# A change to a kernel

A Trainium2 kernel in raw Bass. Each change is traced through the code before it is run; then its result is given, and at the end why.

## The inputs

From the reference program:

~~~python
kernel_name = 'mk_decoder_postln_d1_seqx_r4_9a6dfa'
~~~

The reference program's inputs, by name, type and shape:

~~~text
x: float32 [16, 256, 512]
ctx_2048: float32 [16, 256, 512]
L0_attn_Wq: float32 [512, 512]
L0_attn_bq: float32 [512]
L0_attn_Bq: float32 [16, 512]
L0_attn_Aq: float32 [512, 16]
L0_attn_Wk: float32 [512, 512]
L0_attn_bk: float32 [512]
L0_attn_Bk: float32 [16, 512]
L0_attn_Ak: float32 [512, 16]
L0_attn_Wv: float32 [512, 512]
L0_attn_bv: float32 [512]
L0_attn_Bv: float32 [16, 512]
L0_attn_Av: float32 [512, 16]
L0_attn_Wo: float32 [512, 512]
L0_attn_bo: float32 [512]
L0_attn_Bo: float32 [16, 512]
L0_attn_Ao: float32 [512, 16]
L0_xattn_decay: float32 [1, 16, 1]
L0_ffn_w1: float32 [2048, 512]
L0_ffn_b1: float32 [2048]
L0_ffn_ln_g: float32 [2048]
L0_ffn_ln_b: float32 [2048]
L0_ffn_w2: float32 [512, 2048]
L0_ffn_b2: float32 [512]
~~~

## The kernel

This version passes the check below. Parts that the changes do not touch are left out, as marked.

~~~python
from contextlib import ExitStack
import numpy as np
import concourse.bass as bass
from concourse import mybir
F32 = mybir.dt.float32
F32R = mybir.dt.float32r
BF16 = mybir.dt.bfloat16
FP8 = mybir.dt.float8e4
ACT = mybir.ActivationFunctionType
ALU = mybir.AluOpType
AX_X = mybir.AxisListType.X
P = 128
NB = 16
T = 256
NT = T // P
D = 512
KC = D // P
HEADS = 16
HD = D // HEADS
GH = P // HD
NG = HEADS // GH
RANK = 16
LORA_SCALE = 8.0 / RANK
SM_SCALE = float(HD) ** -0.5
INNER = 2048
FC = INNER // P
FW = 512
NF = INNER // FW
EPS = 1e-5
QMAX = 127.0
SCAN_SCALE = 2.0 ** -48
SCAN_EPS = EPS * SCAN_SCALE * SCAN_SCALE
STATE_MAX = 1e16
VAR_LIMIT = float(np.finfo(np.float32).max) / D * SCAN_SCALE * SCAN_SCALE
ROUND = 12582912.0
NPART = 3
NROW = NPART * NPART
NROWS = 3
LAST_LAG = 3
def decoder_kernel(nc, x, xT, ctxT, W, L, bq, bk, bv, bo, decay, w1T, b1, ln_g, ln_b, w2T, b2, out):
    b1_scratch = nc.dram_tensor("b1_scratch", (NPART, INNER), BF16, kind="Internal").ap()
    with ExitStack() as ctx:
        def sb(name, shape, dt):
            return ctx.enter_context(nc.sbuf_tensor(name, shape, dt))
        w_hi = {n: sb(f"w{n}_hi", [P, KC, D], F32R) for n in "qkvo"}
        w_lo = {n: sb(f"w{n}_lo", [P, KC, D], F32R) for n in "qkvo"}
        w1 = sb("w1", [P, KC, INNER], FP8)
        w2 = sb("w2", [P, FC, D], FP8)
        g_tile = sb("g_tile", [P, INNER], F32)
# ... lines 50 to 58 left out
        neg_half = sb("neg_half", [P, NT], F32)
        neg_round = sb("neg_round", [P, 1], F32)
# ... lines 61 to 68 left out
        v_sb = [sb(f"v_sb{i}", [P, NT, D], F32) for i in range(2)]
# ... lines 70 to 77 left out
        probs = sb("probs", [P, NT, GH, T], F32)
# ... lines 79 to 84 left out
        mean_var = sb("mean_var", [P, 3, NT, 2], F32)
# ... lines 86 to 90 left out
        xq = sb("xq", [P, NT, D + P], BF16)
        xqT = sb("xqT", [P, NT, KC + 1, P], BF16)
        h = [sb(f"h{i}", [P, INNER], F32) for i in range(2 * NT)]
        hqT = sb("hqT", [P, FC, P], BF16)
        junk = sb("junk", [P, INNER], BF16)
        fz = sb("fz", [P, NT, 12], F32)
        fs = sb("fs", [P, NT, 8], F32)
        wave = ctx.enter_context(nc.psum_tensor("wave", [P, GH, FW], F32))
        bank = [wave[:, i, :] for i in range(GH)]
        bank += [ctx.enter_context(nc.psum_tensor(f"bank{i}", [P, FW], F32))[:, :] for i in range(GH, 8)]
        sems = {}
        def sem(name):
            sems[name] = ctx.enter_context(nc.semaphore(name))
            return sems[name]
# ... lines 105 to 121 left out
        u_ffw = [sem(f"u_ffw{i}") for i in range(2 * NT)]
        u_abs = sem("u_abs")
        u_tot = sem("u_tot")
        u_scale = sem("u_scale")
        u_mul = sem("u_mul")
        u_tern = sem("u_tern")
        PE, AC, DV, PO, SP = "pe", "act", "dve", "pool", "sp"
        table = [
            (PE, "shifted_ready", 4), (PE, "scores_ready", 4), (PE, "qk_ready", 4), (PE, "v_ready", 2),
            (PE, "shiftT_ready", 4), (PE, "pv_ready", 4), (PE, "o_ready", 2), (PE, "rT_ready", 2),
            (PE, "f_ready", 8), (PE, "y_ready", 2),
            (AC, "probs_ready", 8), (AC, "v_stored", 2), (AC, "x_hi", 1), (AC, "qk_hi", 8),
            (AC, "shiftT_stored", 4),
# ... lines 135 to 148 left out
        S = {n: sem(n) for _, n, _ in table}
        def wait(eng, name, b, k):
            if b * per[name] + k > 0:
                eng.wait_ge(S[name], b * per[name] + k)
        def alive(j, lag):
            return 0 <= j - lag < NB
        def batches(body):
            for j in range(NB + LAST_LAG):
                body(j)
        def h_of(b, q):
            return h[NT * (b % 2) + q]
        def half_rows(b, q):
            t = h_of(b, q)[:, :].bitcast(BF16)
            return t.rearrange("p (i k) -> p i k", i=2)[:, :, 0:INNER // 2]
        def rows_of(b):
            return rows[b % NROWS]
        users = [("y", 0, 3, "ln3", 1), ("o", 0, 1, "ln1", 1), ("o", 1, 1, "ln1", 4), ("y", 1, 3, "ln3", 4),
                 ("r", 0, 1, "ln2", 1), ("r", 1, 1, "ln2", 4), ("v", 0, -1, "v_stored", 1),
                 ("v", 1, -1, "v_stored", 2)]
        users += [("f", u, 1, "silu_done", u + 1) for u in range(8)]
        bank_no = {u[:2]: 6 + i % 2 for i, u in enumerate(users)}
        def bank_of(name, index):
            return bank[bank_no[name, index]]
        X_MAX, X_AX, X_INV, X_SC, X_MUL, X_DEQ, X_IDEQ, X_R1, X_R2, X_VR, X_MS, X_RMS = range(12)
        R_VE, R_STD, R_USED, R_NB = range(4)
        Z_MAX, Z_AX, Z_INV, Z_SC, Z_MUL, Z_DEQ, Z_RMS = range(7)
        H_SUM, H_NMEAN, H_VS, H_VE, H_RSTD, H_NB, H_ZSS, H_ZMS = range(8)
        def lora(m):
            return (*rows, ctx_sb)[m][:, :, :].rearrange("p a b -> p (a b)")[:, 0:P + D]
        staged = {n: h[i][:, :] for i, n in enumerate("qkvo")}
        def flat(t):
            return t.rearrange("p a b -> p (a b)")
        def merge_bank(m, kc):
            return bank[(4 if m == 1 else 0) + kc]
        block = ctx.enter_context(nc.Block())
        @block.sync
        def _(sp):
# ... lines 186 to 226 left out
            def load_rows(b):
                wait(sp, "out_stored", b - NROWS, 32)
                sp.dma_start(rows_of(b)[:, :, :],
                             x[b].rearrange("(q p) d -> p q d", p=P)).then_inc(S["x_loaded"], 16)
            def store_out(b, q):
                wait(sp, "norm3", b, q + 1)
                sp.dma_start(out[b, q * P:(q + 1) * P, :], rows_of(b)[:, q, :]).then_inc(S["out_stored"], 16)
            def transpose_x(b):
                wait(sp, "xq_stored", b, 1)
                wait(sp, "x_quant", b, 14)
                wait(sp, "f_ready", b - 1, 8)
                sp.dma_start_transpose(out=xqT[:, :, :, :].rearrange("p q k t -> p (q k) t"),
                                       in_=flat(xq[:, :, :])).then_inc(S["xqT_loaded"], 16)
            def transpose_z(b, q):
                wait(sp, "zq_stored", b, q + 1)
                wait(sp, "y_ready", b - 1 + q, 2 - q)
                for i in range(2):
                    sp.dma_start_transpose(out=hqT[:, 8 * i:8 * (i + 1), :],
                                           in_=half_rows(b, q)[:, i, :]).then_inc(S["hqT_loaded"], 16)
# ... lines 246 to 270 left out
                    if alive(j, 1):
                        transpose_x(j - 1)
                    if alive(j, 2):
                        transpose_z(j - 2, 0)
                    if alive(j, 0):
                        load_rows(j)
            batches(body)
            wait(sp, "out_stored", NB - 1, 32)
        @block.gpsimd
        def _(po):
            po.memset(b1_rows[:, :], 0.0).then_inc(u_zero, 1)
            po.memset(flat(xq[:, :, :]), 0.0).then_inc(u_zero, 1)
            po.memset(ident[:, :], 0.0).then_inc(u_pool, 1)
            po.memset(ones[:, :], 1.0).then_inc(u_pool, 1)
            po.memset(neg_half[:, :], -0.5).then_inc(u_pool, 1)
            po.memset(neg_round[:, :], -ROUND).then_inc(u_pool, 1)
            po.wait_ge(u_pool, 1)
            po.affine_select(out=ident[:, :], in_=ident[:, :], compare_op=ALU.not_equal, fill=1.0, base=0,
# ... lines 289 to 295 left out
            def x_lo(b):
                wait(po, "x_hi", b, 1)
                wait(po, "qk_ready", b - 1, 4)
                wait(po, "v_ready", b - 1, 2)
                po.tensor_tensor(flat(xT_lo[:, :, :]), flat(xT_in[:, :, :]), flat(xT_hi[:, :, :].bitcast(F32)),
                                 ALU.subtract).then_inc(S["x_lo"], 1)
            def attn_split(b, c):
                wait(po, "attn_done", b, c + 1)
                if c == 0:
                    wait(po, "o_ready", b - 1, 2)
                po.tensor_scalar(attn_hi[:, c, :], attn[:, :], 1.0, 0.0, ALU.mult,
                                 ALU.add).then_inc(S["attn_split"], 1)
                wait(po, "attn_split", b, 2 * c + 1)
                po.tensor_tensor(attn_lo[:, c, :], attn[:, :], attn_hi[:, c, :].bitcast(F32),
                                 ALU.subtract).then_inc(S["attn_split"], 1)
            def inverse_std1(b):
                r = rstd[:, 0, :, :]
                wait(po, "ln1", b, 6)
                po.tensor_scalar(r[:, R_VE, :], mean_var[:, 0, :, 1], 1.0, EPS, ALU.mult,
                                 ALU.add).then_inc(S["rstd1"], 1)
                wait(po, "rstd1", b, 1)
                po.tensor_tensor(r[:, R_USED, :], r[:, R_VE, :], neg_half[:, :], ALU.pow).then_inc(S["rstd1"], 1)
                wait(po, "rstd1", b, 2)
                for q in range(NT):
                    last = po.tensor_scalar(r[:, R_NB, q:q + 1], mean_var[:, 0, q, 0:1], r[:, R_USED, q:q + 1],
                                            -1.0, ALU.mult, ALU.mult)
                last.then_inc(S["rstd1"], 1)
            def inverse_std2(b):
# ... lines 324 to 327 left out
                wait(po, "rstd2", b, 1)
                po.tensor_tensor(r[:, R_STD, :], r[:, R_VE, :], neg_half[:, :], ALU.pow).then_inc(S["rstd2"], 1)
                wait(po, "rstd2", b, 2)
                for q in range(NT):
                    last = po.tensor_scalar(r[:, R_USED, q:q + 1], var[:, q:q + 1], VAR_LIMIT,
                                            r[:, R_STD, q:q + 1], ALU.is_le, ALU.mult)
                last.then_inc(S["rstd2"], 1)
                wait(po, "rstd2", b, 3)
                for q in range(NT):
                    last = po.tensor_scalar(r[:, R_NB, q:q + 1], mean_var[:, 1, q, 0:1], r[:, R_USED, q:q + 1],
                                            -1.0, ALU.mult, ALU.mult)
                last.then_inc(S["rstd2"], 1)
            def inverse_std3(b, q):
                r = rstd[:, 2, :, q:q + 1]
                wait(po, "ln3", b, 3 * (q + 1))
                po.tensor_scalar(r[:, R_VE, :], mean_var[:, 2, q, 1:2], 1.0, EPS, ALU.mult,
                                 ALU.add).then_inc(S["rstd3"], 1)
                wait(po, "rstd3", b, 3 * q + 1)
                po.tensor_tensor(r[:, R_USED, :], r[:, R_VE, :], neg_half[:, 0:1], ALU.pow).then_inc(S["rstd3"], 1)
                wait(po, "rstd3", b, 3 * q + 2)
                po.tensor_scalar(r[:, R_NB, :], mean_var[:, 2, q, 0:1], r[:, R_USED, :], -1.0, ALU.mult,
                                 ALU.mult).then_inc(S["rstd3"], 1)
            def res1(b):
                wait(po, "x_loaded", b, 16)
                for q in range(NT):
                    po.tensor_tensor(rows_of(b)[:, q, :], rows_of(b)[:, q, :], bo_tile[:, :],
                                     ALU.add).then_inc(S["res1"], 1)
            def res2(b):
                for q in range(NT):
                    wait(po, "x_quant", b, 6 + q)
                    po.tensor_tensor(rows_of(b)[:, q, :], rows_of(b)[:, q, :], b2_tile[:, :],
                                     ALU.add).then_inc(S["res2"], 1)
            def x_rms(b):
                r = rstd[:, 1, R_USED, :]
                wait(po, "rstd2", b, 3)
                wait(po, "x_quant", b - 1, 5)
                po.tensor_tensor(qx[:, X_VR, :], mean_var[:, 1, :, 1], r, ALU.mult).then_inc(S["x_rms"], 1)
                wait(po, "x_rms", b, 1)
                po.tensor_tensor(qx[:, X_MS, :], qx[:, X_VR, :], r, ALU.mult).then_inc(S["x_rms"], 1)
                wait(po, "x_rms", b, 2)
                po.tensor_scalar(qx[:, X_VR, :], qx[:, X_MS, :], 1.0, EPS, ALU.mult,
                                 ALU.add).then_inc(S["x_rms"], 1)
                wait(po, "x_rms", b, 3)
                po.tensor_tensor(qx[:, X_RMS, :], qx[:, X_VR, :], neg_half[:, :], ALU.pow).then_inc(S["x_rms"], 1)
            def neg_mean(b, q):
                wait(po, "gelu_done", b, q + 1)
                po.tensor_scalar(fs[:, q, H_NMEAN:H_NMEAN + 1], fs[:, q, H_SUM:H_SUM + 1], -1.0 / INNER, 0.0,
                                 ALU.mult, ALU.add).then_inc(S["h_stat"], 1)
            def h_rstd(b, q):
                f = fs[:, q, :]
                wait(po, "h_var", b, q + 1)
                po.tensor_scalar(f[:, H_VE:H_VE + 1], f[:, H_VS:H_VS + 1], 1.0 / INNER, EPS, ALU.mult,
                                 ALU.add).then_inc(S["h_stat"], 1)
                wait(po, "h_stat", b, 3 + 3 * q)
                po.tensor_tensor(f[:, H_RSTD:H_RSTD + 1], f[:, H_VE:H_VE + 1], neg_half[:, 0:1],
                                 ALU.pow).then_inc(S["h_stat"], 1)
                wait(po, "h_stat", b, 4 + 3 * q)
                po.tensor_tensor(f[:, H_NB:H_NB + 1], f[:, H_NMEAN:H_NMEAN + 1], f[:, H_RSTD:H_RSTD + 1],
                                 ALU.mult).then_inc(S["h_stat"], 1)
            def g_mul(b, q):
                wait(po, "h_normed", b, q + 1)
                po.tensor_tensor(h_of(b, q)[:, :], h_of(b, q)[:, :], g_tile[:, :], ALU.mult).then_inc(S["g_mul"], 1)
            def z_rms(b, q):
                f = fs[:, q, :]
                wait(po, "z_squared", b, q + 1)
                wait(po, "z_quant", b - 1, 6 * q + 4)
                po.tensor_scalar(f[:, H_ZMS:H_ZMS + 1], f[:, H_ZSS:H_ZSS + 1], 1.0 / INNER, EPS, ALU.mult,
                                 ALU.add).then_inc(S["z_rms"], 1)
                wait(po, "z_rms", b, 2 * q + 1)
                po.tensor_tensor(fz[:, q, Z_RMS:Z_RMS + 1], f[:, H_ZMS:H_ZMS + 1], neg_half[:, 0:1],
                                 ALU.pow).then_inc(S["z_rms"], 1)
            po.wait_ge(u_pool, 9)
            x_lo(0)
            for m, n in ((2, "v"), (3, "o")):
                po.wait_ge(u_hi, m + 1)
                po.tensor_tensor(flat(w_lo[n][:, :, :]), staged[n], flat(w_hi[n][:, :, :].bitcast(F32)),
# ... lines 404 to 439 left out
                if alive(j, 1):
                    res2(j - 1)
                if alive(j, 2):
                    z_rms(j - 2, 1)
                if alive(j, 0):
                    attn_split(j, 3)
            batches(body)
        @block.scalar
        def _(ac):
            def weight_hi(m, n):
                ac.wait_ge(u_merged, KC * (m + 1))
                ac.activation(flat(w_hi[n][:, :, :]), staged[n], ACT.Identity).then_inc(u_hi, 1)
            def probs_of(b, c):
                wait(ac, "shifted_ready", b, c + 1)
                wait(ac, "pv_ready", b, c)
                for kt in range(NT):
                    ac.activation(probs[:, kt, :, :], wave[:, :, kt * T:(kt + 1) * T], ACT.Exp,
                                  scale=SM_SCALE).then_inc(S["probs_ready"], 1)
            def x_hi(b):
                wait(ac, "xT_loaded", b, 16)
                wait(ac, "qk_ready", b - 1, 4)
                wait(ac, "v_ready", b - 1, 2)
                ac.activation(flat(xT_hi[:, :, :]), flat(xT_in[:, :, :]), ACT.Identity).then_inc(S["x_hi"], 1)
            def qk_hi(b, c):
                wait(ac, "qk_ready", b, c + 1)
                wait(ac, "shifted_ready", b, c - 1)
                for i in range(2):
                    ac.activation(qk_parts[c % 2][:, 1 + i, :], bank[5][:, i * T:(i + 1) * T], ACT.Identity,
                                  bias=bias_qk[:, i, c:c + 1]).then_inc(S["qk_hi"], 1)
            def shiftT(b, c):
                wait(ac, "shiftT_ready", b, c + 1)
                wait(ac, "shifted_ready", b, c)
                ac.activation(shift_rows[:, :], bank[0][:, 0:T], ACT.Identity).then_inc(S["shiftT_stored"], 1)
            def v_store(b, q):
                wait(ac, "pv_ready", b - 2, 4)
                wait(ac, "v_ready", b, q + 1)
                ac.activation(v_sb[b % 2][:, q, :], bank_of("v", q), ACT.Identity).then_inc(S["v_stored"], 1)
            def ctx_square(b):
                wait(ac, "ctx_loaded", b, 16)
                ac.activation(flat(ctx_sb[:, :, :]), flat(ctx_sb[:, :, :]), ACT.Square,
                              scale=SCAN_SCALE ** 0.5).then_inc(S["ctx_squared"], 1)
            def normalise(ln, b, q):
                r = rstd[:, ln - 1, :, q:q + 1]
                wait(ac, f"rstd{ln}", b, 3 * (q + 1) if ln == 3 else per[f"rstd{ln}"])
                ac.activation(rows_of(b)[:, q, :], rows_of(b)[:, q, :], ACT.Identity, scale=r[:, R_USED, :],
                              bias=r[:, R_NB, :]).then_inc(S[f"norm{ln}"], 1)
            def xq_store(b):
                wait(ac, "x_quant", b, 7)
                wait(ac, "xqT_loaded", b - 1, 16)
                if b == 0:
                    ac.wait_ge(u_zero, 2)
                ac.activation(xq[:, :, 0:D], x_round[:, :, :], ACT.Identity,
                              bias=neg_round[:, :]).then_inc(S["xq_stored"], 1)
            def zq_store(b, q):
                wait(ac, "z_quant", b, 6 * (q + 1))
                ac.activation(half_rows(b, q), h_of(b, q)[:, :].rearrange("p (i k) -> p i k", i=2), ACT.Identity,
                              bias=neg_round[:, :]).then_inc(S["zq_stored"], 1)
            def silu(b, q):
                for n in range(NF):
                    u = NF * q + n
                    wait(ac, "f_ready", b, u + 1)
                    if n == 0:
                        wait(ac, "hqT_loaded", b - 2, 32 * (q + 1))
                    ac.activation(h_of(b, q)[:, n * FW:(n + 1) * FW], bank_of("f", u), ACT.Silu,
                                  scale=qx[:, X_DEQ, q:q + 1]).then_inc(S["silu_done"], 1)
            def gelu(b, q):
                wait(ac, "silu_done", b, NF * (q + 1))
                wait(ac, "h_stat", b - 1, 2 + 3 * (q + 1))
                ac.activation(h_of(b, q)[:, :], h_of(b, q)[:, :], ACT.Gelu,
                              accum_out=fs[:, q, H_SUM:H_SUM + 1]).then_inc(S["gelu_done"], 1)
            def h_var(b, q):
                wait(ac, "h_stat", b, q + 1)
                if q == 0:
                    wait(ac, "z_squared", b - 1, 2)
                else:
                    wait(ac, "h_var", b, 1)
                ac.activation(junk[:, :], h_of(b, q)[:, :], ACT.Square, bias=fs[:, q, H_NMEAN:H_NMEAN + 1],
                              accum_out=fs[:, q, H_VS:H_VS + 1]).then_inc(S["h_var"], 1)
            def h_norm(b, q):
                wait(ac, "h_stat", b, 5 + 3 * q)
                ac.activation(h_of(b, q)[:, :], h_of(b, q)[:, :], ACT.Identity, scale=fs[:, q, H_RSTD:H_RSTD + 1],
                              bias=fs[:, q, H_NB:H_NB + 1]).then_inc(S["h_normed"], 1)
            def z_square(b, q):
                wait(ac, "z_added", b, 2 * q + 1)
                if q == 0:
                    wait(ac, "h_var", b, 2)
                else:
                    wait(ac, "z_squared", b, 1)
                ac.activation(junk[:, :], h_of(b, q)[:, :], ACT.Square,
                              accum_out=fs[:, q, H_ZSS:H_ZSS + 1]).then_inc(S["z_squared"], 1)
# ... lines 530 to 628 left out
                if alive(j, -1):
                    shiftT(j + 1, 0)
                if alive(j, 1):
                    silu(j - 1, 1)
                    gelu(j - 1, 0)
                    gelu(j - 1, 1)
            batches(body)
        @block.vector
        def _(dv):
            def merge(m, n):
                dv.wait_ge(u_w[n], 16)
                dv.wait_ge(u_merge, m + 1)
                for kc in range(KC):
                    w = staged[n][:, kc * D:(kc + 1) * D]
                    dv.scalar_tensor_tensor(w, merge_bank(m, kc)[:, :], LORA_SCALE, w, ALU.mult,
                                            ALU.add).then_inc(u_merged, 1)
            def weight_lo(m, n):
                dv.wait_ge(u_hi, m + 1)
# ... lines 647 to 679 left out
                dv.tensor_tensor(attn[:, :], bank[4][:, 0:T], inverse[:, :], ALU.mult).then_inc(S["attn_done"], 1)
            def scan(b):
                wait(dv, "ctx_squared", b, 1)
                for c in range(KC):
                    dv.tensor_tensor_scan(ctx_sb[:, c, :], decay_col[:, c:c + 1].to_broadcast([P, T]),
                                          ctx_sb[:, c, :], 0.0, ALU.mult, ALU.add).then_inc(S["scan_done"], 1)
                wait(dv, "scan_done", b, KC)
                dv.tensor_scalar(flat(ctx_sb[:, :, :]), flat(ctx_sb[:, :, :]), STATE_MAX, -STATE_MAX, ALU.min,
                                 ALU.max).then_inc(S["scan_done"], 1)
            def statistics(ln, b, q, k, tile_rows):
                name = f"ln{ln}"
                wait(dv, name, b, k)
                dv.bn_stats(stats[:, ln - 1, q, :], tile_rows).then_inc(S[name], 1)
                wait(dv, name, b, k + 1)
                dv.bn_aggr(mean_var[:, ln - 1, q, :], stats[:, ln - 1, q, :]).then_inc(S[name], 1)
            def layernorm1_sum(b, q):
                wait(dv, "o_ready", b, q + 1)
                wait(dv, "res1", b, q + 1)
                dv.tensor_tensor(rows_of(b)[:, q, :], bank_of("o", q), rows_of(b)[:, q, :],
                                 ALU.add).then_inc(S["ln1"], 1)
                statistics(1, b, q, 3 * q + 1, rows_of(b)[:, q, :])
            def layernorm2_sum(b, q):
                wait(dv, "rT_ready", b, q + 1)
                wait(dv, "norm1", b, q + 1)
                dv.scalar_tensor_tensor(rows_of(b)[:, q, :], bank_of("r", q), SCAN_SCALE, rows_of(b)[:, q, :],
                                        ALU.add, ALU.mult).then_inc(S["ln2"], 1)
                statistics(2, b, q, 3 * q + 1, rows_of(b)[:, q, :])
            def quantise_x(b):
                if b == 0:
                    dv.wait_ge(u_zero, 2)
                def f(k):
                    return qx[:, k, :]
                step = [0]
                def done(ins):
                    step[0] += 1
                    ins.then_inc(S["x_quant"], 1)
                    wait(dv, "x_quant", b, step[0])
                wait(dv, "norm2", b, 2)
                wait(dv, "silu_done", b - 1, 8)
                wait(dv, "xqT_loaded", b - 1, 16)
                done(dv.tensor_reduce(f(X_MAX), rows_of(b)[:, :, :], axis=AX_X, op=ALU.max,
                                      apply_absolute_value=True))
                wait(dv, "x_rms", b, 4)
                done(dv.tensor_tensor(f(X_AX), f(X_MAX), f(X_RMS), ALU.mult))
                done(dv.tensor_scalar(f(X_INV), f(X_AX), 1e-5, 1.0 / QMAX, ALU.max, ALU.mult))
                done(dv.reciprocal(f(X_SC), f(X_INV)))
                done(dv.tensor_tensor(f(X_MUL), f(X_SC), f(X_RMS), ALU.mult))
                for q in range(NT):
                    step[0] += 1
                    dv.tensor_scalar(x_round[:, q, :], rows_of(b)[:, q, :], qx[:, X_MUL, q:q + 1], ROUND,
                                     ALU.mult, ALU.add).then_inc(S["x_quant"], 1)
                done(dv.tensor_scalar(f(X_DEQ), f(X_INV), w_mean[:, 0:1], None, ALU.mult))
                done(dv.reciprocal(f(X_IDEQ), f(X_DEQ)))
                left = f(X_IDEQ)
                for k in range(NPART):
                    part = xq[:, :, D + NPART * k:D + NPART * (k + 1)]
                    done(dv.tensor_copy(part, left.unsqueeze(2).to_broadcast([P, NT, NPART])))
                    if k < NPART - 1:
                        rest = f((X_R1, X_R2)[k])
                        done(dv.tensor_tensor(rest, left, xq[:, :, D + NPART * k], ALU.subtract))
                        left = rest
            def z_add(b, q):
                wait(dv, "g_mul", b, q + 1)
                dv.tensor_tensor(h_of(b, q)[:, :], h_of(b, q)[:, :], b_tile[:, :], ALU.add).then_inc(S["z_added"], 1)
            def z_max(b, q):
                wait(dv, "z_added", b, 2 * q + 1)
                dv.tensor_reduce(fz[:, q, Z_MAX:Z_MAX + 1], h_of(b, q)[:, :], axis=AX_X, op=ALU.max,
                                 apply_absolute_value=True).then_inc(S["z_added"], 1)
            def quantise_z(b, q):
                def f(k):
                    return fz[:, q, k:k + 1]
                step = [6 * q]
                def done(ins):
                    step[0] += 1
                    ins.then_inc(S["z_quant"], 1)
                    wait(dv, "z_quant", b, step[0])
                wait(dv, "z_added", b, 2 * (q + 1))
                wait(dv, "z_rms", b, 2 * (q + 1))
                done(dv.tensor_tensor(f(Z_AX), f(Z_MAX), f(Z_RMS), ALU.mult))
                done(dv.tensor_scalar(f(Z_INV), f(Z_AX), 1e-5, 1.0 / QMAX, ALU.max, ALU.mult))
                done(dv.reciprocal(f(Z_SC), f(Z_INV)))
                done(dv.tensor_tensor(f(Z_MUL), f(Z_SC), f(Z_RMS), ALU.mult))
                wait(dv, "ln3", b - 1, 3 * q + 1)
                done(dv.tensor_scalar(f(Z_DEQ), f(Z_INV), w_mean[:, 1:2], None, ALU.mult))
                wait(dv, "z_squared", b, q + 1)
                dv.tensor_scalar(h_of(b, q)[:, :], h_of(b, q)[:, :], f(Z_MUL), ROUND, ALU.mult,
                                 ALU.add).then_inc(S["z_quant"], 1)
            def layernorm3_sum(b, q):
                wait(dv, "y_ready", b, q + 1)
                wait(dv, "res2", b, q + 1)
                dv.scalar_tensor_tensor(rows_of(b)[:, q, :], bank_of("y", q), fz[:, q, Z_DEQ:Z_DEQ + 1],
                                        rows_of(b)[:, q, :], ALU.mult, ALU.add).then_inc(S["ln3"], 1)
                statistics(3, b, q, 3 * q + 1, rows_of(b)[:, q, :])
            def ternary(n):
                w = h[n % 4][:, :]
                g = n // 4
                dv.tensor_scalar(w, w, w_scale[:, g:g + 1], ROUND, ALU.mult, ALU.add).then_inc(u_mul, 1)
                dv.wait_ge(u_mul, 2 * n + 1)
                dv.tensor_scalar(w, w, ROUND + 1.0, ROUND - 1.0, ALU.min, ALU.max).then_inc(u_mul, 1)
            def weight_scale(g):
                dv.wait_ge(u_gain, 16 * 6)
                dv.wait_ge(u_abs, 4 * (g + 1))
                dv.tensor_reduce(w_sum[:, g:g + 1], w_abs[:, 4 * g:4 * g + 4], axis=AX_X,
                                 op=ALU.add).then_inc(u_scale, 1)
                dv.wait_ge(u_tot, g + 1)
                dv.tensor_scalar(w_mean[:, g:g + 1], bank[7][:, 0:1], 1.0 / (D * INNER), 1e-5, ALU.mult,
# ... lines 786 to 864 left out
                    qk_lo(j + 1, 1)
                if alive(j, 2):
                    z_max(j - 2, 1)
                    quantise_z(j - 2, 1)
                if alive(j, 0):
                    scan(j)
            batches(body)
        @block.tensor
        def _(pe):
            def lora_product(m):
                t = lora(m)
                pe.wait_ge(u_lora["qkvo"[m]], 16)
                if m >= 2:
                    pe.wait_ge(u_merged, KC * m if m == 3 else KC)
                for kc in range(KC):
                    at = slice(kc * HD, (kc + 1) * HD)
                    last = pe.matmul(merge_bank(m, kc)[:, :], t[at, 0:P], t[at, P:P + D], start=True, stop=True)
                last.then_inc(u_merge, 1)
            for m in range(3):
                lora_product(m)
            def split_product(psum, terms, first=True, final=True):
                pairs = [p for lh, ll, rh, rl in terms for p in ((lh, rh), (lh, rl), (ll, rh))]
                for i, (lhsT, rhs) in enumerate(pairs):
                    last = pe.matmul(psum, lhsT, rhs, start=(first and i == 0), stop=(final and i == len(pairs) - 1))
                return last
# ... lines 890 to 916 left out
            def shifted(b, c):
                wait(pe, "shiftT_stored", b, c + 1)
                parts = qk_parts[c % 2]
                for kt in range(NT):
                    ks = slice(kt * P, (kt + 1) * P)
                    for i, (qp, kp) in enumerate(((0, 2), (1, 2), (1, 3), (None, None))):
                        for head in range(GH):
                            at = slice(head * HD, (head + 1) * HD)
                            keys = ones_wide[at, :] if kp is None else parts[at, kp, ks]
                            queries = shift_rows[at, :] if qp is None else parts[at, qp, :]
                            last = pe.matmul(bank[head][:, kt * T:(kt + 1) * T], keys, queries,
                                             start=(i == 0), stop=(i == 3))
                last.then_inc(S["shifted_ready"], 1)
# ... lines 930 to 943 left out
            def take(j, name, index, needs, b, k):
                at = [u[:2] for u in users].index((name, index))
                where = bank_no[name, index]
                for back in range(1, len(users) + 1):
                    n = (at - back) % len(users)
                    prior, i, lag, reader, count_read = users[n]
                    it = j - (1 if n >= at else 0)
                    if bank_no[prior, i] == where and alive(it, lag):
                        wait(pe, reader, it - lag, count_read)
                        break
                wait(pe, needs, b, k)
                return bank[where]
            def v(j, q):
                p = take(j, "v", q, "x_lo", j + 1, 1)
                split_product(p[:, :], [(xT_hi[:, kc, q * P:(q + 1) * P], xT_lo[:, kc, q * P:(q + 1) * P],
                                         w_hi["v"][:, kc, :], w_lo["v"][:, kc, :])
                                        for kc in range(KC)]).then_inc(S["v_ready"], 1)
            def o_terms(q, kcs):
                return [(attn_hi[:, kc, q * P:(q + 1) * P], attn_lo[:, kc, q * P:(q + 1) * P],
                         w_hi["o"][:, kc, :], w_lo["o"][:, kc, :]) for kc in kcs]
            def o_first_half(j, q):
                p = take(j, "o", q, "attn_split", j - 1, 8)
                split_product(p[:, :], o_terms(q, (0, 1)), final=False)
            def o_second_half(j, q):
                split_product(bank_of("o", q)[:, :], o_terms(q, (2, 3)), first=False).then_inc(S["o_ready"], 1)
            def r(j, q):
                p = take(j, "r", q, "scan_done", j - 1, 5)
                for kc in range(KC):
                    last = pe.transpose(p[:, kc * P:(kc + 1) * P], ctx_sb[:, kc, q * P:(q + 1) * P], ident[:, :])
                last.then_inc(S["rT_ready"], 1)
            def f(j, u):
                q, n = divmod(u, NF)
                p = take(j, "f", u, "xqT_loaded", j - 1, 16)
                for kc in range(KC):
                    pe.matmul(p[:, :], xqT[:, q, kc, :], w1[:, kc, n * FW:(n + 1) * FW], start=(kc == 0), stop=False)
                pe.matmul(p[:, :], xqT[:, q, KC, :], b1_rows[:, n * FW:(n + 1) * FW], start=False,
                          stop=True).then_inc(S["f_ready"], 1)
            def y(j, q):
                p = take(j, "y", q, "hqT_loaded", j - 3, 32 * (q + 1))
                for k in range(FC):
                    last = pe.matmul(p[:, :], hqT[:, k, :], w2[:, k, :], start=(k == 0), stop=(k == FC - 1))
                last.then_inc(S["y_ready"], 1)
            def weight_total(g):
                pe.wait_ge(u_scale, 3 * g + 1)
                if g == 0:
                    wait(pe, "v_stored", 0, 2)
                else:
                    wait(pe, "ln1", 0, 1)
                pe.matmul(bank[7][:, 0:1], ones[:, 0:1].to_broadcast([P, P]), w_sum[:, g:g + 1], start=True,
                          stop=True).then_inc(u_tot, 1)
                pe.wait_ge(u_scale, 3 * g + 2)
# ... lines 995 to 1072 left out
                if alive(j, 1):
                    for u in range(NF, 2 * NF):
                        f(j, u)
                if alive(j, -1):
                    shifted(j + 1, 0)
            batches(body)
def kernel(**inputs):
    import concourse.bacc as bacc
    from concourse.bass_utils import run_bass_kernel_spmd
    a = {n: np.asarray(v) for n, v in inputs.items()}
    arrays = {}
    def put(name, value):
        arrays[name] = np.ascontiguousarray(value)
    def channels_first(v):
        return v.reshape(NB, T, KC, P).transpose(0, 3, 2, 1)
# ... lines 1088 to 1107 left out
    ap = {n: nc.dram_tensor(n, v.shape, mybir.dt.from_np(v.dtype), kind="ExternalInput").ap()
          for n, v in arrays.items()}
    out = nc.dram_tensor("out", (NB, T, D), F32, kind="ExternalOutput").ap()
# ... lines 1111 to 1117 left out
~~~

## The check

Each version is built for the chip and then run in the instruction-level simulator with its race detector on. The run must end, and the outputs must be finite and agree with the reference within bounds. A version can fail by a data race, a semaphore race, a deadlock, NaN or inf, wrong values, a read of memory that it has not written, or a refusal by the build. The simulator fills memory that was never written with NaN and refuses most reads of bytes that still belong to an earlier tile.

## Change 1, to the kernel above

~~~diff
--- before.py
+++ after.py
@@ -36,7 +36,6 @@
 NPART = 3
 NROW = NPART * NPART
 NROWS = 3
-LAST_LAG = 3
 def decoder_kernel(nc, x, xT, ctxT, W, L, bq, bk, bv, bo, decay, w1T, b1, ln_g, ln_b, w2T, b2, out):
     b1_scratch = nc.dram_tensor("b1_scratch", (NPART, INNER), BF16, kind="Internal").ap()
     with ExitStack() as ctx:
@@ -94,6 +93,7 @@
         hqT = sb("hqT", [P, FC, P], BF16)
         junk = sb("junk", [P, INNER], BF16)
         fz = sb("fz", [P, NT, 12], F32)
+        fz_last = sb("fz_last", [P, NT, 12], F32)
         fs = sb("fs", [P, NT, 8], F32)
         wave = ctx.enter_context(nc.psum_tensor("wave", [P, GH, FW], F32))
         bank = [wave[:, i, :] for i in range(GH)]
@@ -125,6 +125,12 @@
         u_scale = sem("u_scale")
         u_mul = sem("u_mul")
         u_tern = sem("u_tern")
+        d_gain_dve = sem("d_gain_dve")
+        d_gain_pool = sem("d_gain_pool")
+        d_round = sem("d_round")
+        d_zq = sem("d_zq")
+        d_hqT = {k: sem(f"d_hqT{k[0]}_{k[1]}_{k[2]}") for k in ((1, 1, 0), (1, 1, 1), (0, 0, 0), (0, 0, 1), (0, 1, 0),
+                                                               (0, 1, 1))}
         PE, AC, DV, PO, SP = "pe", "act", "dve", "pool", "sp"
         table = [
             (PE, "shifted_ready", 4), (PE, "scores_ready", 4), (PE, "qk_ready", 4), (PE, "v_ready", 2),
@@ -153,7 +159,7 @@
         def alive(j, lag):
             return 0 <= j - lag < NB
         def batches(body):
-            for j in range(NB + LAST_LAG):
+            for j in range(NB):
                 body(j)
         def h_of(b, q):
             return h[NT * (b % 2) + q]
@@ -167,8 +173,23 @@
                  ("v", 1, -1, "v_stored", 2)]
         users += [("f", u, 1, "silu_done", u + 1) for u in range(8)]
         bank_no = {u[:2]: 6 + i % 2 for i, u in enumerate(users)}
-        def bank_of(name, index):
-            return bank[bank_no[name, index]]
+        LAST, PRIOR, THIRD = NB - 1, NB - 2, NB - 3
+        drain_bank = {("o", LAST, 0): 7, ("o", LAST, 1): 6, ("r", LAST, 0): 2, ("r", LAST, 1): 3,
+                      ("y", THIRD, 0): 0, ("y", THIRD, 1): 1, ("y", PRIOR, 0): 4, ("y", PRIOR, 1): 5,
+                      ("y", LAST, 0): 6, ("y", LAST, 1): 7}
+        drain_bank.update({("f", LAST, u): (4, 5, 6, 7, 0, 1, 2, 3)[u] for u in range(8)})
+        def bank_of(name, index, b):
+            return bank[drain_bank.get((name, b, index), bank_no[name, index])]
+        def drain_hqT(b, q):
+            if b == PRIOR and q == 0:
+                return hqT[:, :, :]
+            if b == LAST and q == 1:
+                t = v_sb[PRIOR % 2][:, :, :].rearrange("p q d -> p (q d)").bitcast(BF16)
+            else:
+                t = probs[:, LAST - b if b == PRIOR else 0, :, :].rearrange("p i t -> p (i t)").bitcast(BF16)
+            return t.rearrange("p (k t) -> p k t", t=P)
+        def fz_of(b):
+            return fz_last if b == LAST else fz
         X_MAX, X_AX, X_INV, X_SC, X_MUL, X_DEQ, X_IDEQ, X_R1, X_R2, X_VR, X_MS, X_RMS = range(12)
         R_VE, R_STD, R_USED, R_NB = range(4)
         Z_MAX, Z_AX, Z_INV, Z_SC, Z_MUL, Z_DEQ, Z_RMS = range(7)
@@ -274,7 +295,33 @@
                         transpose_z(j - 2, 0)
                     if alive(j, 0):
                         load_rows(j)
+            def drain_transpose(b, q):
+                for i in range(2):
+                    if b == LAST:
+                        sp.wait_ge(d_zq, 2 * q + i + 1)
+                    else:
+                        wait(sp, "zq_stored", b, q + 1)
+                    if b == LAST and q == 1:
+                        wait(sp, "pv_ready", PRIOR, 4)
+                    else:
+                        wait(sp, "pv_ready", LAST, 4)
+                    sp.dma_start_transpose(out=drain_hqT(b, q)[:, 8 * i:8 * (i + 1), :],
+                                           in_=half_rows(b, q)[:, i, :]).then_inc(d_hqT[LAST - b, q, i], 16)
+            def drain():
+                transpose_z(THIRD, 1)
+                transpose_x(LAST)
+                store_out(THIRD, 0)
+                store_out(THIRD, 1)
+                transpose_z(PRIOR, 0)
+                drain_transpose(PRIOR, 1)
+                drain_transpose(LAST, 0)
+                drain_transpose(LAST, 1)
+                store_out(PRIOR, 0)
+                store_out(PRIOR, 1)
+                store_out(LAST, 0)
+                store_out(LAST, 1)
             batches(body)
+            drain()
             wait(sp, "out_stored", NB - 1, 32)
         @block.gpsimd
         def _(po):
@@ -386,7 +433,8 @@
                                  ALU.mult).then_inc(S["h_stat"], 1)
             def g_mul(b, q):
                 wait(po, "h_normed", b, q + 1)
-                po.tensor_tensor(h_of(b, q)[:, :], h_of(b, q)[:, :], g_tile[:, :], ALU.mult).then_inc(S["g_mul"], 1)
+                done = d_gain_pool if b >= PRIOR else S["g_mul"]
+                po.tensor_tensor(h_of(b, q)[:, :], h_of(b, q)[:, :], g_tile[:, :], ALU.mult).then_inc(done, 1)
             def z_rms(b, q):
                 f = fs[:, q, :]
                 wait(po, "z_squared", b, q + 1)
@@ -394,7 +442,7 @@
                 po.tensor_scalar(f[:, H_ZMS:H_ZMS + 1], f[:, H_ZSS:H_ZSS + 1], 1.0 / INNER, EPS, ALU.mult,
                                  ALU.add).then_inc(S["z_rms"], 1)
                 wait(po, "z_rms", b, 2 * q + 1)
-                po.tensor_tensor(fz[:, q, Z_RMS:Z_RMS + 1], f[:, H_ZMS:H_ZMS + 1], neg_half[:, 0:1],
+                po.tensor_tensor(fz_of(b)[:, q, Z_RMS:Z_RMS + 1], f[:, H_ZMS:H_ZMS + 1], neg_half[:, 0:1],
                                  ALU.pow).then_inc(S["z_rms"], 1)
             po.wait_ge(u_pool, 9)
             x_lo(0)
@@ -443,7 +491,33 @@
                     z_rms(j - 2, 1)
                 if alive(j, 0):
                     attn_split(j, 3)
+            def drain():
+                res1(LAST)
+                neg_mean(PRIOR, 0)
+                neg_mean(PRIOR, 1)
+                inverse_std1(LAST)
+                inverse_std2(LAST)
+                x_rms(LAST)
+                h_rstd(PRIOR, 0)
+                h_rstd(PRIOR, 1)
+                inverse_std3(THIRD, 0)
+                inverse_std3(THIRD, 1)
+                g_mul(PRIOR, 1)
+                res2(LAST)
+                z_rms(PRIOR, 0)
+                z_rms(PRIOR, 1)
+                neg_mean(LAST, 0)
+                neg_mean(LAST, 1)
+                h_rstd(LAST, 0)
+                h_rstd(LAST, 1)
+                g_mul(LAST, 1)
+                z_rms(LAST, 0)
+                z_rms(LAST, 1)
+                for b in (PRIOR, LAST):
+                    for q in range(NT):
+                        inverse_std3(b, q)
             batches(body)
+            drain()
         @block.scalar
         def _(ac):
             def weight_hi(m, n):
@@ -473,7 +547,7 @@
             def v_store(b, q):
                 wait(ac, "pv_ready", b - 2, 4)
                 wait(ac, "v_ready", b, q + 1)
-                ac.activation(v_sb[b % 2][:, q, :], bank_of("v", q), ACT.Identity).then_inc(S["v_stored"], 1)
+                ac.activation(v_sb[b % 2][:, q, :], bank_of("v", q, b), ACT.Identity).then_inc(S["v_stored"], 1)
             def ctx_square(b):
                 wait(ac, "ctx_loaded", b, 16)
                 ac.activation(flat(ctx_sb[:, :, :]), flat(ctx_sb[:, :, :]), ACT.Square,
@@ -500,7 +574,7 @@
                     wait(ac, "f_ready", b, u + 1)
                     if n == 0:
                         wait(ac, "hqT_loaded", b - 2, 32 * (q + 1))
-                    ac.activation(h_of(b, q)[:, n * FW:(n + 1) * FW], bank_of("f", u), ACT.Silu,
+                    ac.activation(h_of(b, q)[:, n * FW:(n + 1) * FW], bank_of("f", u, b), ACT.Silu,
                                   scale=qx[:, X_DEQ, q:q + 1]).then_inc(S["silu_done"], 1)
             def gelu(b, q):
                 wait(ac, "silu_done", b, NF * (q + 1))
@@ -632,7 +706,49 @@
                     silu(j - 1, 1)
                     gelu(j - 1, 0)
                     gelu(j - 1, 1)
+            def drain_zq_store(q):
+                h_halves = h_of(LAST, q)[:, :].rearrange("p (i k) -> p i k", i=2)
+                for i in range(2):
+                    if i == 0:
+                        ac.wait_ge(d_round, q + 1)
+                    else:
+                        wait(ac, "z_quant", LAST, 6 * (q + 1))
+                    ac.activation(half_rows(LAST, q)[:, i, :], h_halves[:, i, :], ACT.Identity,
+                                  bias=neg_round[:, :]).then_inc(d_zq, 1)
+            def drain():
+                zq_store(THIRD, 1)
+                normalise(1, LAST, 0)
+                normalise(1, LAST, 1)
+                h_var(PRIOR, 0)
+                h_var(PRIOR, 1)
+                normalise(2, LAST, 0)
+                normalise(2, LAST, 1)
+                h_norm(PRIOR, 0)
+                xq_store(LAST)
+                h_norm(PRIOR, 1)
+                normalise(3, THIRD, 0)
+                normalise(3, THIRD, 1)
+                silu(LAST, 0)
+                z_square(PRIOR, 0)
+                silu(LAST, 1)
+                z_square(PRIOR, 1)
+                gelu(LAST, 0)
+                gelu(LAST, 1)
+                h_var(LAST, 0)
+                h_var(LAST, 1)
+                h_norm(LAST, 0)
+                h_norm(LAST, 1)
+                zq_store(PRIOR, 0)
+                zq_store(PRIOR, 1)
+                z_square(LAST, 0)
+                z_square(LAST, 1)
+                drain_zq_store(0)
+                drain_zq_store(1)
+                for b in (PRIOR, LAST):
+                    for q in range(NT):
+                        normalise(3, b, q)
             batches(body)
+            drain()
         @block.vector
         def _(dv):
             def merge(m, n):
@@ -695,13 +811,13 @@
             def layernorm1_sum(b, q):
                 wait(dv, "o_ready", b, q + 1)
                 wait(dv, "res1", b, q + 1)
-                dv.tensor_tensor(rows_of(b)[:, q, :], bank_of("o", q), rows_of(b)[:, q, :],
+                dv.tensor_tensor(rows_of(b)[:, q, :], bank_of("o", q, b), rows_of(b)[:, q, :],
                                  ALU.add).then_inc(S["ln1"], 1)
                 statistics(1, b, q, 3 * q + 1, rows_of(b)[:, q, :])
             def layernorm2_sum(b, q):
                 wait(dv, "rT_ready", b, q + 1)
                 wait(dv, "norm1", b, q + 1)
-                dv.scalar_tensor_tensor(rows_of(b)[:, q, :], bank_of("r", q), SCAN_SCALE, rows_of(b)[:, q, :],
+                dv.scalar_tensor_tensor(rows_of(b)[:, q, :], bank_of("r", q, b), SCAN_SCALE, rows_of(b)[:, q, :],
                                         ALU.add, ALU.mult).then_inc(S["ln2"], 1)
                 statistics(2, b, q, 3 * q + 1, rows_of(b)[:, q, :])
             def quantise_x(b):
@@ -739,15 +855,20 @@
                         done(dv.tensor_tensor(rest, left, xq[:, :, D + NPART * k], ALU.subtract))
                         left = rest
             def z_add(b, q):
-                wait(dv, "g_mul", b, q + 1)
+                if b < PRIOR:
+                    wait(dv, "g_mul", b, q + 1)
+                elif q == 0:
+                    dv.wait_ge(d_gain_dve, b - PRIOR + 1)
+                else:
+                    dv.wait_ge(d_gain_pool, b - PRIOR + 1)
                 dv.tensor_tensor(h_of(b, q)[:, :], h_of(b, q)[:, :], b_tile[:, :], ALU.add).then_inc(S["z_added"], 1)
             def z_max(b, q):
                 wait(dv, "z_added", b, 2 * q + 1)
-                dv.tensor_reduce(fz[:, q, Z_MAX:Z_MAX + 1], h_of(b, q)[:, :], axis=AX_X, op=ALU.max,
+                dv.tensor_reduce(fz_of(b)[:, q, Z_MAX:Z_MAX + 1], h_of(b, q)[:, :], axis=AX_X, op=ALU.max,
                                  apply_absolute_value=True).then_inc(S["z_added"], 1)
             def quantise_z(b, q):
                 def f(k):
-                    return fz[:, q, k:k + 1]
+                    return fz_of(b)[:, q, k:k + 1]
                 step = [6 * q]
                 def done(ins):
                     step[0] += 1
@@ -759,15 +880,21 @@
                 done(dv.tensor_scalar(f(Z_INV), f(Z_AX), 1e-5, 1.0 / QMAX, ALU.max, ALU.mult))
                 done(dv.reciprocal(f(Z_SC), f(Z_INV)))
                 done(dv.tensor_tensor(f(Z_MUL), f(Z_SC), f(Z_RMS), ALU.mult))
-                wait(dv, "ln3", b - 1, 3 * q + 1)
+                if b < LAST:
+                    wait(dv, "ln3", b - 1, 3 * q + 1)
                 done(dv.tensor_scalar(f(Z_DEQ), f(Z_INV), w_mean[:, 1:2], None, ALU.mult))
                 wait(dv, "z_squared", b, q + 1)
-                dv.tensor_scalar(h_of(b, q)[:, :], h_of(b, q)[:, :], f(Z_MUL), ROUND, ALU.mult,
-                                 ALU.add).then_inc(S["z_quant"], 1)
+                if b < LAST:
+                    dv.tensor_scalar(h_of(b, q)[:, :], h_of(b, q)[:, :], f(Z_MUL), ROUND, ALU.mult,
+                                     ALU.add).then_inc(S["z_quant"], 1)
+                else:
+                    for i, done in ((0, d_round), (1, S["z_quant"])):
+                        half = h_of(b, q)[:, i * INNER // 2:(i + 1) * INNER // 2]
+                        dv.tensor_scalar(half, half, f(Z_MUL), ROUND, ALU.mult, ALU.add).then_inc(done, 1)
             def layernorm3_sum(b, q):
                 wait(dv, "y_ready", b, q + 1)
                 wait(dv, "res2", b, q + 1)
-                dv.scalar_tensor_tensor(rows_of(b)[:, q, :], bank_of("y", q), fz[:, q, Z_DEQ:Z_DEQ + 1],
+                dv.scalar_tensor_tensor(rows_of(b)[:, q, :], bank_of("y", q, b), fz_of(b)[:, q, Z_DEQ:Z_DEQ + 1],
                                         rows_of(b)[:, q, :], ALU.mult, ALU.add).then_inc(S["ln3"], 1)
                 statistics(3, b, q, 3 * q + 1, rows_of(b)[:, q, :])
             def ternary(n):
@@ -868,7 +995,36 @@
                     quantise_z(j - 2, 1)
                 if alive(j, 0):
                     scan(j)
+            def gain(b, q):
+                wait(dv, "h_normed", b, q + 1)
+                dv.tensor_tensor(h_of(b, q)[:, :], h_of(b, q)[:, :], g_tile[:, :], ALU.mult).then_inc(d_gain_dve, 1)
+            def drain():
+                layernorm1_sum(LAST, 0)
+                layernorm1_sum(LAST, 1)
+                layernorm2_sum(LAST, 0)
+                layernorm2_sum(LAST, 1)
+                layernorm3_sum(THIRD, 0)
+                layernorm3_sum(THIRD, 1)
+                quantise_x(LAST)
+                gain(PRIOR, 0)
+                z_add(PRIOR, 0)
+                z_max(PRIOR, 0)
+                z_add(PRIOR, 1)
+                z_max(PRIOR, 1)
+                quantise_z(PRIOR, 0)
+                quantise_z(PRIOR, 1)
+                gain(LAST, 0)
+                z_add(LAST, 0)
+                z_max(LAST, 0)
+                z_add(LAST, 1)
+                quantise_z(LAST, 0)
+                z_max(LAST, 1)
+                quantise_z(LAST, 1)
+                for b in (PRIOR, LAST):
+                    for q in range(NT):
+                        layernorm3_sum(b, q)
             batches(body)
+            drain()
         @block.tensor
         def _(pe):
             def lora_product(m):
@@ -965,15 +1121,17 @@
                 p = take(j, "o", q, "attn_split", j - 1, 8)
                 split_product(p[:, :], o_terms(q, (0, 1)), final=False)
             def o_second_half(j, q):
-                split_product(bank_of("o", q)[:, :], o_terms(q, (2, 3)), first=False).then_inc(S["o_ready"], 1)
+                split_product(bank_of("o", q, j - 1)[:, :], o_terms(q, (2, 3)), first=False).then_inc(S["o_ready"], 1)
             def r(j, q):
-                p = take(j, "r", q, "scan_done", j - 1, 5)
+                r_product(take(j, "r", q, "scan_done", j - 1, 5), q)
+            def r_product(p, q):
                 for kc in range(KC):
                     last = pe.transpose(p[:, kc * P:(kc + 1) * P], ctx_sb[:, kc, q * P:(q + 1) * P], ident[:, :])
                 last.then_inc(S["rT_ready"], 1)
             def f(j, u):
+                f_product(take(j, "f", u, "xqT_loaded", j - 1, 16), u)
+            def f_product(p, u):
                 q, n = divmod(u, NF)
-                p = take(j, "f", u, "xqT_loaded", j - 1, 16)
                 for kc in range(KC):
                     pe.matmul(p[:, :], xqT[:, q, kc, :], w1[:, kc, n * FW:(n + 1) * FW], start=(kc == 0), stop=False)
                 pe.matmul(p[:, :], xqT[:, q, KC, :], b1_rows[:, n * FW:(n + 1) * FW], start=False,
@@ -983,6 +1141,47 @@
                 for k in range(FC):
                     last = pe.matmul(p[:, :], hqT[:, k, :], w2[:, k, :], start=(k == 0), stop=(k == FC - 1))
                 last.then_inc(S["y_ready"], 1)
+            def drain_o(q, reader, b, count_read):
+                wait(pe, reader, b, count_read)
+                p = bank_of("o", q, LAST)[:, :]
+                split_product(p, o_terms(q, range(KC))).then_inc(S["o_ready"], 1)
+            def drain_f(u, reader, b, count_read):
+                wait(pe, reader, b, count_read)
+                f_product(bank_of("f", u, LAST), u)
+            def drain_y(b, q):
+                for k in range(FC):
+                    if b == THIRD and k == 0:
+                        wait(pe, "hqT_loaded", b, 32 * (q + 1))
+                    elif b == PRIOR and q == 0 and k == 0:
+                        wait(pe, "hqT_loaded", b, 32)
+                    elif (b == LAST or b == PRIOR and q == 1) and k % 8 == 0:
+                        pe.wait_ge(d_hqT[LAST - b, q, k // 8], 16)
+                    rows_T = hqT[:, :, :] if b == THIRD else drain_hqT(b, q)
+                    last = pe.matmul(bank_of("y", q, b)[:, :], rows_T[:, k, :], w2[:, k, :], start=(k == 0),
+                                     stop=(k == FC - 1))
+                last.then_inc(S["y_ready"], 1)
+            def drain():
+                wait(pe, "attn_split", LAST, 8)
+                drain_o(0, "silu_done", PRIOR, 8)
+                drain_o(1, "silu_done", PRIOR, 7)
+                wait(pe, "probs_ready", LAST, 8)
+                wait(pe, "scan_done", LAST, 5)
+                for q in range(NT):
+                    r_product(bank_of("r", q, LAST), q)
+                drain_y(THIRD, 0)
+                drain_y(THIRD, 1)
+                wait(pe, "xqT_loaded", LAST, 16)
+                drain_f(0, "attn_done", LAST, 4)
+                drain_f(1, "qk_lo", LAST, 8)
+                drain_f(2, "ln1", LAST, 4)
+                drain_f(3, "ln1", LAST, 1)
+                drain_f(4, "ln3", THIRD, 1)
+                drain_f(5, "ln3", THIRD, 4)
+                drain_f(6, "ln2", LAST, 1)
+                drain_f(7, "ln2", LAST, 4)
+                for at, (b, q) in enumerate(((PRIOR, 0), (PRIOR, 1), (LAST, 0), (LAST, 1))):
+                    wait(pe, "silu_done", LAST, at + 1)
+                    drain_y(b, q)
             def weight_total(g):
                 pe.wait_ge(u_scale, 3 * g + 1)
                 if g == 0:
@@ -1076,6 +1275,7 @@
                 if alive(j, -1):
                     shifted(j + 1, 0)
             batches(body)
+            drain()
 def kernel(**inputs):
     import concourse.bacc as bacc
     from concourse.bass_utils import run_bass_kernel_spmd
~~~

### Trace

1. Hunks in order.
- `LAST_LAG` goes and `batches` runs j = 0..15. A 96-byte `fz_last` is added.
- New semaphores: `d_gain_dve`, `d_gain_pool`, `d_round`, `d_zq` and six `d_hqT`.
- `drain_bank` remaps PSUM banks for o/r/f of batch 15 and y of batches 13..15. `bank_of` takes b.
- `drain_hqT` reuses `probs` and `v_sb[0]` as bf16. `fz_of` selects `fz_last` for batch 15.
- SP, Pool, ACT, DVE and PE each get a `drain()`.
- Pool's `g_mul` signals `d_gain_pool` from batch 14. DVE's `gain` does q = 0.
- `z_add`, `quantise_z` and `drain_zq_store` change their waits and split the last rounding in halves.
- PE gets `r_product`, `f_product`, `drain_o`, `drain_f` and `drain_y`.

2. Constants: LAST = 15, PRIOR = 14, THIRD = 13. Rows are b % 3, so batches 13, 14 and 15 occupy rows 1, 2 and 0, with no overlap. `h_of(15)` and `h_of(13)` share buffers. `silu(15, q)` waits `hqT_loaded` of 13 at 32*(q+1), which closes that reuse.

3. Are the PSUM banks handed over properly?
- o(15,0) in bank 7 waits `silu_done` 14 at 8 (f7), and o(15,1) in bank 6 waits 7 (f6).
- r in banks 2, 3 and y(13) in banks 0, 1 follow `wait(pe, "probs_ready", LAST, 8)`, the last reading of `wave`.
- f0 in bank 4 waits `attn_done` 4, and f1 in bank 5 waits `qk_lo` 8. The body of `qk_lo` is partly left out.
- f2 in bank 6 waits `ln1` 4, f3 in bank 7 `ln1` 1, f4 and f5 `ln3` of 13 at 1 and 4, f6 and f7 `ln2` at 1 and 4. Each count is the sum instruction that reads that bank (3q+1).
- y(14,0), y(14,1), y(15,0), y(15,1) in banks 4..7 wait `silu_done` 15 at 1..4, the readers of f0..f3. The banks close.

4. Do the borrowed buffers fit? `probs[:, i]` is 4*256 fp32 = 2048 bf16 = 16*128, and `v_sb[0]` is 2*512 fp32, also 2048 bf16. Writes into `probs` wait `pv_ready` 15 at 4. The write into `v_sb[0]` waits `pv_ready` 14 at 4, and batch 15 uses `v_sb[1]`. Each `d_hqT` semaphore has one DMA and a wait of 16, so no two DMAs fill one count. The keys (1,1,i), (0,0,i), (0,1,i) match the waits.

5. Split rounding: `for i, done in (...)` rebinds the local `done` only after its last call. Per q, five `done` calls plus one second-half increment give z_quant 6. `half_rows` half 0 is fp32 words 0..511 and half 1 words 1024..1535, each inside its own input half. ACT on half 0 therefore does not touch what DVE rounds in half 1. `d_round` q+1 and `d_zq` 2q+i+1 each have one engine as incrementer, in order.

6. Gain: `d_gain_dve` reaches 1 and 2 for batches 14 and 15 at q = 0, `d_gain_pool` likewise at q = 1. `z_add` waits b-PRIOR+1. `z_added` runs 1, 2, 3, 4 in both DVE orders, and `quantise_z(15,0)` needs only 2.

7. Deadlock? SP needs `zq_store(13,1)`, the first in ACT's drain, then y(13,0), which needs only the body's transpose. `transpose_x(15)` needs `xq_store(15)`, which follows `normalise(2, 15)`. Pool's `x_rms(15)` comes after `neg_mean(14)`, whose gelu is in body j = 15. `h_var(14)` then feeds `h_rstd`. `z_square(14,0)` follows `silu(15,0)`, which needs f0..f3, and none of those needs batch 14's z. No cycle appears in the printed lines.

8. Small state reused between batches 14 and 15. `fz` is doubled. Are `mean_var[:, 2, q, :]` and `rstd[:, 2, :, q]` protected? Neither carries a batch index.
- DVE writes: `statistics(3, b, q, ...)` ends in `dv.bn_aggr(mean_var[:, ln - 1, q, :], ...)`, with waits on `ln3` only.
- Pool reads: `inverse_std3(b, q)` reads `mean_var[:, 2, q, 1:2]` and later `mean_var[:, 2, q, 0:1]`, waiting only on `ln3` and `rstd3`.

9. The pair: Pool `inverse_std3(14,0)` reads `mean_var[:, 2, 0, :]`, and DVE `layernorm3_sum(15,0)` overwrites it. DVE's tail order is ln3(14,0), (14,1), (15,0), (15,1). For (15,0) the waits are `y_ready` 15 at 1 and `res2` 15 at 1, then its own `ln3`. Can either imply that Pool's `inverse_std3(14,0)` finished?
- `res2(15)` is far earlier in Pool's list.
- y(15,0) waits `silu_done` 15 at 3 and `d_hqT[0,0,i]`. Those come from `drain_transpose(15,0)`, which waits `d_zq` 1 and 2, from `drain_zq_store(0)`, from `quantise_z(15,0)`. The last Pool work behind that is `z_rms(15,0)`, which stands before the final `inverse_std3` loop.
- y(14,1), ahead of it on PE, waits the transpose of 14, whose Pool ancestors are older still.
No path runs from `inverse_std3(14,0)` to the overwriting `bn_aggr`. The `rstd3` semaphore is waited on only by Pool and by ACT's `normalise(3, ...)`.

10. Could an ACT link supply the path? `normalise(3,14,0)` is issued after `drain_zq_store(1)`, and its `norm3` is waited on only by SP's `store_out(14,0)`. SP issues that after all drain transposes. So nothing returns to DVE or PE.

11. The same gap shows for `rstd[:, 2, :, 0]`. Pool's `inverse_std3(15,0)` writes R_VE, R_USED and R_NB after `ln3` 15 at 3. ACT's `normalise(3,14,0)` reads R_USED and R_NB, waiting `rstd3` 14 at 3. Pool has no wait on `norm3`. Since `ln3` of 15 does not depend on `normalise(3,14,0)` (step 10), this write after read is also unordered; q = 1 repeats both. The Trainium skill's architecture page says that engines run in parallel and synchronize only through semaphores, so position in separate lists gives no order.

12. Was the earlier pair, 13 against 14, ordered? `inverse_std3(13)` precedes `z_rms(14,...)` on Pool, which `quantise_z(14)` waits for on DVE, before ln3(14). `normalise(3,13)` precedes `silu(15,0)` on ACT, which y(14) waits for. Those close, so only batches 14 to 15 are exposed, where the closing loops place all layer-norm-3 work after the z work.

13. Forecast: banks, borrowed buffers, counts and progress hold. The remaining fault is certain as a missing order: `mean_var[:, 2]` (DVE over Pool's reads) and `rstd[:, 2]` (Pool over ACT's reads) between batches 14 and 15. The values may well come out right because the matmuls of y(15) take time, so the race detector is the likely first failure. Left-out lines of `attn_norm`, `weighted` and `body` do not bear on this.

Verdict before the run: it fails with a data race (chance of passing: 17 in 100).

### Result

The version failed with a data race.

~~~text
RaceCondition: Single-core race (core 0)
WRITE(mean_var) without proper synchronization with prior op READ(mean_var) which is Pool instruction #757, but this WRITE is only synchronized with Pool instructions through #756.
Prior Instruction I-1975 :  PL TensorScalarPtr wait:S[ln3]>=87 out=[dt.float32@rstd_set+16:[[24, 128], [1, 1]]] in=[dt.float32@mean_var_set+9:[[12, 128], [1, 1]], 1, 0.00001] op0=AluOpType.mult reverse0=False op1=AluOpType.add reverse1=False apply_transpose=False is_tensor_scalar_addr=False is_scalar_tensor_tensor=False is_tensor_tensor_scan=False negate_second_output=False  update:S[rstd3]++1
Current Instruction I-7045 : DVE BNStatsAggregate wait:S[ln3]>=92 out=[dt.float32@mean_var_set+8:[[12, 128], [1, 2]]] in=[dt.float32@stats_set+24:[[36, 128], [1, 6]]]  update:S[ln3]++1
~~~

## Trying a fix

Step 9 found this: `ln3`>=87 is Pool's `inverse_std3(14,0)` reading `mean_var`, and `ln3`>=92 is DVE's overwriting `bn_aggr` of batch 15, covered only through Pool #756. Step 11's `rstd` reuse needs a wait too. Each overwriter, for both q, must wait for batch 14's reader.

~~~diff
--- before.py
+++ after.py
@@ -387,4 +387,6 @@
             def inverse_std3(b, q):
                 r = rstd[:, 2, :, q:q + 1]
+                if b == LAST:
+                    wait(po, "norm3", PRIOR, q + 1)
                 wait(po, "ln3", b, 3 * (q + 1))
                 po.tensor_scalar(r[:, R_VE, :], mean_var[:, 2, q, 1:2], 1.0, EPS, ALU.mult,
@@ -893,4 +895,6 @@
                         dv.tensor_scalar(half, half, f(Z_MUL), ROUND, ALU.mult, ALU.add).then_inc(done, 1)
             def layernorm3_sum(b, q):
+                if b == LAST:
+                    wait(dv, "rstd3", PRIOR, 3 * (q + 1))
                 wait(dv, "y_ready", b, q + 1)
                 wait(dv, "res2", b, q + 1)
~~~

`rstd3` 87 and 90 follow Pool's last reads of `mean_var` for batch 14; `norm3` 29 and 30 follow ACT's reads of `rstd`. DVE, Pool and ACT all finish that batch 14 work without needing a batch 15 layer norm 3, so no cycle forms. Both semaphores have one incrementing engine. The main risk is a second fault that this race hid, perhaps in a left-out line about banks 4 and 5. Chance of passing: 86 in 100.

The patched version passed the check.

The pass confirms that the wait on `rstd3` ends the reported race and that no deadlock follows; the patched version was not run on a chip. It cures the fault by real order. The `norm3` wait, for the `rstd` reuse, was not tested alone, so no run shows its need. The DVE wait also holds back the sum for batch 15, where only `bn_aggr` needed it, so that overlap is given up.

## Why change 1 failed

The deciding rule is the one that step 11 takes from the Trainium skill's architecture page: engines synchronize only through semaphores. Before the change, the likely guard was `quantise_z`'s wait on `z_rms`, with the older `inverse_std3` ahead of it on Pool; that part of `body` is left out. A chip is open to wrong statistics too, since no wait holds DVE's overwrite back until Pool has read; how often that would occur is not run.

The trace in hindsight. Steps 8 and 9 decided it: they name the pair in the message and follow each wait back to work ahead of the final Pool loop.

Step 9 stops at `z_rms(15,0)` along the y(15,0) path; DVE's own earlier `quantise_z(15,1)` also covers `z_rms(15,1)`, without reaching the read.

Step 11's second fault, on `rstd[:, 2]`, was not the one reported. The patched version closes it as well, so no run shows it by itself. The pass fits steps 3 to 7. Step 3's bank 5 handover rests on `qk_lo`, whose definition is left out whole, not partly as that step says. Step 7's "needs only the body's transpose" is too narrow: on PE, y(13,0) also stands behind the drain's waits on `attn_split`, `silu_done`, `probs_ready` and `scan_done`, which no drain list has to raise, so its conclusion holds.

To carry over. When an epilogue regroups the last iterations so that the same stage of two batches runs back to back, check every buffer that the two batches share for an order from its last readers to its next writer. Work that formerly stood between the two may have carried that order.
